# A change to a kernel

A Trainium2 kernel in raw Bass. Each change is traced through the code before it is run; then its result is given, and at the end why.

## The inputs

From the reference program:

~~~python
kernel_name = 'mk_vit_tower_d1_tok_img1024_r4_e47d9e'
~~~

The reference program's inputs, by name, type and shape:

~~~text
x: float32 [64, 3, 96, 96]
L0_tok_cls_token: float32 [1, 1, 256]
L0_tok_cls_pos_embedding: float32 [1, 1, 256]
L0_tok_ln1_g: float32 [768]
L0_tok_ln1_b: float32 [768]
L0_tok_W: float32 [768, 256]
L0_tok_bias: float32 [256]
L0_tok_ln2_g: float32 [256]
L0_tok_ln2_b: float32 [256]
L0_attn_Wqkv: float32 [256, 768]
L0_attn_bqkv: float32 [768]
L0_attn_Wout: float32 [256, 256]
L0_attn_bout: float32 [256]
L0_ffn_W1: float32 [1024, 256]
L0_ffn_b1: float32 [1024]
L0_ffn_W2: float32 [256, 1024]
L0_ffn_b2: float32 [256]
~~~

## The kernel

This version passes the check below. Parts that the changes do not touch are left out, as marked.

~~~python
from contextlib import ExitStack
import numpy as np
import concourse.bass as bass
from concourse import mybir
ALU = mybir.AluOpType
ACT = mybir.ActivationFunctionType
AX = mybir.AxisListType
F32 = mybir.dt.float32
BF16 = mybir.dt.bfloat16
B, CH, IMG, PS = 64, 3, 96, 16
HP = IMG // PS
TOK = HP * HP + 1
D = 256
NH, HD = 16, 16
F = 1024
PD = CH * PS * PS
KP = PD // 128
# ... lines 18 to 31 stand in the diff
MAGIC = 12582912.0
QB = 127.0
NW = F * D
def head_order():
    return [4 * r + 2 * c + e for c in range(2) for r in range(4) for e in range(2)]
def shape_constants():
    token = np.minimum(128 * np.arange(NT + 1)[None, :] + np.arange(128)[:, None], B * TOK - 1)
    pos = (token % TOK).astype(np.float32)
    inv = (1.0 / np.float32(10000.0) ** (np.arange(0, HD, 2, dtype=np.float32) / np.float32(HD))).astype(np.float32)
# ... lines 41 to 61 left out
def live(t, n):
    return not isinstance(t, int) or 0 <= t < n
# ... lines 64 to 71 left out
def vit_block(nc, a, out):
    with ExitStack() as ctx:
# ... lines 74 to 78 left out
        ident = tab[:, 0:128]
# ... lines 80 to 92 left out
        w1t = sb("w1t", [128, 2, F], BF16)
        w2t = sb("w2t", [128, 8, D], BF16)
# ... lines 95 to 109 left out
        wrc = sb("wrc", [128, 2])
        ximg = sb("ximg", [128, NT + 1, PD])
        h = sb("h", [128, NT + 1, D])
        qkT = sb("qkT", [128, 6, COLS])
        vsc = nc.dram_tensor("vsc", (COLS + 16, VROW), F32, kind="Internal").ap()
        def carve(region, layout):
            at, made = 0, []
            for shape, dt in layout:
                n = int(np.prod(shape)) // (2 if dt == BF16 else 1)
                part = region[:, at:at + n]
                at += n
                if dt == BF16:
                    part = part.bitcast(BF16)
                if len(shape) > 1:
                    names = "abc"[:len(shape)]
                    sizes = {k: int(z) for k, z in zip(names, shape)}
                    part = part.rearrange(f"p ({' '.join(names)}) -> p {' '.join(names)}", **sizes)
                made.append(part)
            assert at <= region.shape[1], (at, region.shape)
            return made
        early = qkT[:, :, :].rearrange("p m c -> p (m c)")
        w_raw, offs, brow, bhi, bres, bmid = carve(early, [
            ([KP, D], F32), ([7 * D], F32), ([D], F32), ([4 * D], BF16), ([4 * D], F32), ([4 * D], BF16)])
        cls0, cls1, b2n, qko = (offs[0:K3, a * D:b * D] for a, b in ((0, 1), (1, 2), (2, 3), (4, 7)))
        bfix = offs[:, 3 * D:4 * D]
        pix = ximg[:, :, :].rearrange("p t n -> p (t n)")
        GPX = 6 * PD
        w1, w2 = carve(pix[:, 0:GPX], [([2, F], F32), ([8, D], F32)])
# ... lines 138 to 147 stand in the diff
            "cset g1_done mrow crow y_off bmix b_hi b_res b_mid b_done wg_done hot_done "
# ... lines 149 to 157 stand in the diff
        ).split()
        S = {n: sem(n) for n in names}
        ld_x = [sem(f"ld_x{t}") for t in range(NT + 1)]
        def cols(canvas, t, n):
            return canvas[:, :, bass.ds(128 * t, n)]
        def spread_row(v, n, parts=128):
            return bass.AP(v.tensor, v.offset, [[0, parts], [1, n]])
        def two(name, shape, dt=F32):
            return [sb(f"{name}{u}", shape, dt) for u in range(2)]
        xT = two("xT", [128, KP, 128])
        st = two("st", [128, 4, 6])
        mv = two("mv", [128, 4, 2])
        rs = two("rs", [128, 4])
# ... lines 171 to 177 stand in the diff
        def rows(t):
            return RL if isinstance(t, int) and t == NT else 128
        def war(eng, s, t, behind=2):
            if not isinstance(t, int) or t >= behind:
                eng.wait_ge(S[s], t - behind + 1)
# ... lines 183 to 185 left out
        ps_xT = bass.AP(ps, 0, [[4096, 128], [128, KP], [1, 128]])
        ps_mean = ps[:, 6, 0:D]
        ps_off = ps[:, 7, 0:D]
        def ps_y(u):
            return ps[:, 2 + u, 0:D]
        ps_pos = ps[:, 4, 0:D]
        ps_hT = ps[:, 5, 0:D].rearrange("p (k c) -> p k c", k=2)
        ps_v = ps[:, 5, D:2 * D]
        def qk_bank(t):
            if t % 2 == 0 or t <= NT - LAG + 1:
                return 6
            return 4 if t == NT - 1 else 1
# ... lines 198 to 214 stand in the diff
        ps_n2T = bass.AP(ps, 2048, [[4096, 128], [128, 8], [1, 128]])
        def ps_e(u):
            return ps[:, 6 + u, 0:D]
        block = ctx.enter_context(nc.Block())
        @block.sync
        def _(sp):
            def load_x(t):
                n = rows(t)
                sp.dma_start(ximg[0:n, t, :], a["x"][128 * t:128 * t + n, :]).then_inc(ld_x[t], 16)
            w_rows = a["W"].rearrange("(k p) n -> p k n", p=128)
            sp.dma_start(w_raw[:, 0:3, :], w_rows[:, 0:3, :]).then_inc(S["ld_w0"], 16)
            sp.dma_start(w_raw[:, 3:6, :], w_rows[:, 3:6, :]).then_inc(S["ld_w1"], 16)
            sp.wait_ge(S["ld_w0"], 16)
            load_x(0)
            load_x(1)
            sp.wait_ge(S["ld_offs"], 16)
            load_x(2)
            load_x(3)
            sp.dma_start(w_o[:], a["Wo"].rearrange("(k p) n -> p k n", p=128)).then_inc(S["ld_o"], 16)
            sp.dma_start(offs[0:112, 4 * D:7 * D], spread_row(a["offsets"][4 * D:7 * D], 3 * D, 112)).then_inc(S["ld_rows"], 16)
            load_x(4)
            load_x(5)
            sp.dma_start(w_qk[:], a["Wqk"].rearrange("(k p) n -> p k n", p=128)).then_inc(S["ld_qk"], 16)
            load_x(6)
            sp.dma_start(w_v[:], a["Wv"].rearrange("(k p) n -> p k n", p=128)).then_inc(S["ld_v"], 16)
            load_x(7)
            sp.dma_start(tab[:, FTAB:NTAB], a["table"][:, FTAB:NTAB]).then_inc(S["ld_rot"], 16)
            load_x(8)
            sp.dma_start(wide[:, D:2 * D + F], spread_row(a["rows"][D:2 * D + F], D + F)).then_inc(S["ld_wide"], 16)
            for t in range(9, NT + 1):
                load_x(t)
# ... lines 246 to 262 stand in the diff
            for t in range(NT):
# ... lines 264 to 274 stand in the diff
                sp.wait_ge(S["e_out"], t + 1)
                n = rows(t)
                sp.dma_start(flat_out[128 * t:128 * t + n, :], ob[t % 2][0:n, :]).then_inc(S[f"stored{t % 2}"], 16)
            sp.wait_ge(S["stored0"], 16 * (NT // 2 + 1))
            sp.wait_ge(S["stored1"], 16 * (NT // 2))
        @block.tensor
        def _(pe):
            def weight_means():
                pe.wait_ge(S["g1_done"], 1)
                for k in range(KP):
                    if k % 3 == 0:
                        pe.wait_ge(S[f"ld_w{k // 3}"], 16)
                    mm = pe.matmul(ps_mean, bass.AP(g1s, k, [[KP, 128], [0, 128]]), w_raw[:, k, :],
                                   start=(k == 0), stop=(k == KP - 1))
                mm.then_inc(S["mrow"], 1)
            def patch_offset():
                for k in range(KP):
                    mm = pe.matmul(ps_off, bass.AP(byp, k, [[2 * KP + 2, 128], [0, 128]]), w_raw[:, k, :],
                                   start=(k == 0), stop=(k == KP - 1))
                mm.then_inc(S["crow"], 1)
            def out_offset():
                pe.wait_ge(S["ld_o"], 16)
                for k in range(2):
                    mm = pe.matmul(ps[0:K3, 7, 0:D], bass.AP(byp, 2 * KP + k, [[2 * KP + 2, 128], [0, K3]]),
                                   w_o[:, k, :], start=(k == 0), stop=(k == 1))
                mm.then_inc(S["orow"], 1)
# ... lines 301 to 303 left out
            def turn_pixels(t):
# ... lines 305 to 309 left out
                for k in range(KP):
                    mm = pe.transpose(ps_xT[:, k, 0:n], ximg[0:n, t, 128 * k:128 * k + 128], ident[0:n, 0:n])
                mm.then_inc(S["x_turned"], 1)
            def patch_product(t):
                pe.wait_ge(S["x_evac"], t + 1)
                war(pe, "y_scaled", t)
                if t == 16:
                    pe.wait_ge(S["w_rc"], 1)
                n, dst = rows(t), ps_y(t % 2)
                for k in range(KP):
                    if t == 0:
                        pe.wait_ge(S["wg_done"], k + 1)
                    mm = pe.matmul(dst[0:n, :], xT[t % 2][:, k, 0:n], w_in[:, k, :], start=(k == 0),
                                   stop=(k == KP - 1))
                mm.then_inc(S["y_ready"], 1)
# ... lines 325 to 330 left out
            def value_product(t):
# ... lines 332 to 336 left out
                for k in range(2):
                    mm = pe.matmul(ps_v[0:n, :], hnT[t % HB][:, k, 0:n], w_v[:, k, :], start=(k == 0), stop=(k == 1))
                mm.then_inc(S["v_ready"], 1)
            def turn_h(t):
# ... lines 341 to 344 left out
                for k in range(2):
                    mm = pe.transpose(ps_hT[:, k, 0:n], hn[t % 2][0:n, 128 * k:128 * k + 128], ident[0:n, 0:n])
                mm.then_inc(S["h_turned"], 1)
            def qk_product(t):
# ... lines 349 to 357 left out
                n, dst = rows(t), ps_qk(t)
                for k in range(2):
                    pe.matmul(dst[0:n, :], hnT[t % HB][:, k, 0:n], w_qk[:, k, :], start=(k == 0), stop=False)
                add_rows(dst[0:n, :], t, QK_ROWS).then_inc(S["qk_ready"], 1)
            def turn_qk(t):
# ... lines 363 to 365 left out
                for k in range(4):
                    mm = pe.transpose(ps_qkT[:, k, 0:n], qa[t % 2][0:n, 128 * k:128 * k + 128], ident[0:n, 0:n])
                mm.then_inc(S["qk_turned"], 1)
# ... lines 369 to 381 left out
            def patch_step(s):
                if live(s - LAG - 2, NT + 1):
                    turn_qk(s - LAG - 2)
                if live(s - 1, NT + 1):
                    if s == 15:
                        weight_total()
                    patch_product(s - 1)
                if live(s, NT + 1):
                    turn_pixels(s)
                if live(s - LAG, NT + 1):
                    qk_product(s - LAG)
                    value_product(s - LAG)
                if live(s - 4, NT + 1):
                    turn_h(s - 4)
                if live(s - 2, NT + 1):
                    position_rows(s - 2)
            pe.wait_ge(S["cset"], 1)
            for i in range(9):
                pe.matmul(ps[:, 7, 0:128], onesf[:, :], onesf[:, :], start=True, stop=True)
# ... lines 401 to 403 left out
            for s in range(1, LAG):
                early_step(s)
            for s in range(LAG, NT + LAG - 1):
                patch_step(s)
            def scores(p):
# ... lines 409 to 484 stand in the diff
                    pe.matmul(ps_z[0:n, :], qkT[:, k, 128 * t:128 * t + n], w_o[:, k, :], start=(k == 0), stop=False)
                add_rows(ps_z[0:n, :], t, O_ROWS).then_inc(S["z_ready"], 1)
            def turn_n(t):
                pe.wait_ge(S["r_rnd"], t + 1)
                war(pe, "n_evac", t, 1)
                n = rows(t)
                for k in range(2):
                    mm = pe.transpose(ps_nT[:, k, 0:n], hn[t % 2][0:n, 128 * k:128 * k + 128], ident[0:n, 0:n])
                mm.then_inc(S["n_turned"], 1)
            def up(t):
# ... lines 495 to 497 left out
                for j in range(2):
                    for k in range(2):
                        mm = pe.matmul(ps_f[0:n, 512 * j:512 * j + 512], nT[t % 2][:, k, 0:n],
                                       w1t[:, k, 512 * j:512 * j + 512], start=(k == 0), stop=(k == 1))
                mm.then_inc(S["f_ready"], 1)
            def turn_hidden(t):
# ... lines 504 to 506 left out
                for k in range(8):
                    mm = pe.transpose(ps_n2T[:, k, 0:n], hd[t % 3][0:n, 128 * k:128 * k + 128], ident[0:n, 0:n])
                mm.then_inc(S["f_turned"], 1)
            def down(t):
# ... lines 511 to 513 left out
                for k in range(8):
                    mm = pe.matmul(ps_e(t % 2)[0:n, :], n2T[t % 2][:, k, 0:n], w2t[:, k, :], start=(k == 0),
                                   stop=(k == 7))
                mm.then_inc(S["e_ready"], 1)
            def ffn_step(s):
                if live(s, NT + 1):
                    out_product(s)
                if live(s - 3, NT + 1):
                    turn_n(s - 3)
                if live(s - 8, NT + 1):
                    down(s - 8)
                if live(s - 6, NT + 1):
# ... lines 526 to 544 stand in the diff
            v.memset(onesf[:, :], 1.0).then_inc(S["cset"], 1)
            v.memset(nhalf[:, :], -0.5).then_inc(S["cset"], 1)
            v.memset(ones_c[:, :], 1.0)
            v.memset(steps_of[:, :, :], 1.0)
            v.memset(less_magic[:, :], -MAGIC)
            v.memset(magic[:, :], MAGIC).then_inc(S["m_set"], 1)
            def htile(t):
                return h[:, :, :].rearrange("p t d -> p (t d)")[:, bass.ds(D * t, D)]
# ... lines 553 to 567 left out
            def y_scale(t):
# ... lines 569 to 573 left out
                v.scalar_tensor_tensor(out=ymid[t % 2][0:n, :], in0=ps_y(t % 2)[0:n, :], scalar=rs[t % 2][0:n, 0:1],
                                       in1=yoff[0:n, :], op0=ALU.mult, op1=ALU.add).then_inc(S["y_scaled"], 1)
# ... lines 576 to 588 left out
            def y_centre(t):
                n = rows(t)
                v.scalar_tensor_tensor(out=ymid[t % 2][0:n, :], in0=ymid[t % 2][0:n, :], scalar=mv[t % 2][0:n, 1, 0:1],
                                       in1=g2[0:n, :], op0=ALU.subtract, op1=ALU.mult).then_inc(S["y_mid"], 1)
            def h_first(t):
# ... lines 594 to 597 left out
                v.scalar_tensor_tensor(out=h[0:n, t, :], in0=ymid[t % 2][0:n, :], scalar=rs[t % 2][0:n, 1:2],
                                       in1=ps_pos[0:n, :], op0=ALU.mult, op1=ALU.add).then_inc(S["h_ready"], 1)
# ... lines 600 to 620 left out
            v.tensor_scalar(g1s[:, :], g1, 1.0 / PD, None, ALU.mult).then_inc(S["g1_done"], 1)
# ... lines 622 to 635 left out
            v.tensor_tensor(cls0, cls0, cls1, ALU.add).then_inc(S["bmix"], 1)
            v.wait_ge(S["ld_pe"], 16)
            v.scalar_tensor_tensor(out=b2n, in0=b2n, scalar=tcol(patch_o), in1=tab[0:K3, pe_o:pe_o + D],
                                   op0=ALU.mult, op1=ALU.add).then_inc(S["bmix"], 1)
            v.wait_ge(S["bmix"], 2)
            v.scalar_tensor_tensor(out=brow[0:K3, :], in0=cls0, scalar=tcol(cls_o), in1=b2n,
                                   op0=ALU.mult, op1=ALU.add).then_inc(S["bmix"], 1)
# ... lines 643 to 645 left out
            leave_out(bres[0:K3, py], bhi[0:K3, py], 0, brow[0:K3, :]).then_inc(S["b_res"], 1)
# ... lines 647 to 649 left out
            leave_out(pos_rows[:, py], bmid[0:K3, py], 1, bres[0:K3, py]).then_inc(S["b_done"], 1)
# ... lines 651 to 661 left out
            def rotate_sin(t):
# ... lines 663 to 666 left out
                v.tensor_tensor(qb[u][0:n, :].rearrange("p (h a i) -> p h a i", a=2, i=HD // 2), turned, sinb,
                                ALU.mult).then_inc(S["qk_rot"], 1)
            v.wait_ge(S["ld_g2"], 16)
            def weight_scales():
                v.wait_ge(S["w_tot"], 1)
                v.tensor_scalar(wsc[:, :], ps_w, 1.0 / NW, EPS, ALU.mult, ALU.max).then_inc(S["w_sc"], 1)
                v.wait_ge(S["w_sc"], 1)
                v.reciprocal(wrc[:, :], wsc[:, :]).then_inc(S["w_rc"], 1)
            def patch_step(s):
                if live(s - 3, NT + 1):
                    h_first(s - 3)
                if live(s - LAG - 1, NT + 1):
                    rotate_cos(s - LAG - 1)
                if live(s - 3, NT + 1):
                    h_stats(s - 3)
                if live(s - LAG - 1, NT + 1):
                    rotate_sin(s - LAG - 1)
                if live(s - 3, NT + 1):
                    h_mean(s - 3)
                if live(s - 2, NT + 1) and s > 2:
                    y_scale(s - 2)
                if live(s - 3, NT + 1):
                    h_var(s - 3)
                if s == 16:
                    weight_scales()
                if live(s - 1, NT + 1) and s > 2:
                    pixel_stats(s - 1)
                if live(s - 2, NT + 1) and s > 2:
                    y_stats(s - 2)
                if live(s - 1, NT + 1) and s > 2:
                    pixel_mean(s - 1)
                if live(s - 2, NT + 1) and s > 2:
                    y_mean(s - 2)
                    y_var(s - 2)
                if live(s - 1, NT + 1) and s > 2:
                    pixel_var(s - 1)
                if live(s - 2, NT + 1):
                    y_centre(s - 2)
            for s in range(2, NT + LAG):
                patch_step(s)
                if s == 5:
                    v.wait_ge(S["ld_rows"], 16)
                    v.wait_ge(S["orow"], 1)
                    v.tensor_tensor(qko[:, 2 * D:3 * D], ps[0:K3, 7, 0:D], qko[:, 2 * D:3 * D], ALU.add).then_inc(S["bmix"], 1)
                if s == 6:
                    v.wait_ge(S["b_hi"], 2)
                    leave_out(bres[0:K3, qo], bhi[0:K3, qo], 0, qko).then_inc(S["b_res"], 1)
                if s == 8:
# ... lines 715 to 755 stand in the diff
                v.tensor_tensor(h[0:n, t, :], ps_z[0:n, :], h[0:n, t, :], ALU.add).then_inc(S["r_sum"], 1)
            def token_stats(t):
                v.wait_ge(S["r_sum"], t + 1)
                n = rows(t)
                v.bn_stats(st[t % 2][0:n, 0, :], h[0:n, t, :]).then_inc(S["r_stat"], 1)
            def token_mean(t):
                v.wait_ge(S["r_stat"], t + 1)
                war(v, "r_norm", t)
                n = rows(t)
                v.bn_aggr(mv[t % 2][0:n, 3, :], st[t % 2][0:n, 0, :]).then_inc(S["r_aggr"], 1)
            def largest(x, c, src, t, j, before):
# ... lines 767 to 777 left out
            def steps_per_unit(j):
                v.wait_ge(S["q_xs"], j + 1)
                v.reciprocal(sc[j % 8][:, 4:6], sc[j % 8][:, 2:4]).then_inc(S["q_rc"], 1)
            def hidden_sum(t):
# ... lines 782 to 787 left out
                v.scalar_tensor_tensor(out=hd[t % 3][0:n, :], in0=ps_f[0:n, :], scalar=sc[t % 8][0:n, 6:7],
                                       in1=fb1[0:n, :], op0=ALU.mult, op1=ALU.add).then_inc(S["f_sum"], 1)
            def finish(t):
# ... lines 791 to 797 left out
                v.scalar_tensor_tensor(out=ob[u][0:n, :], in0=ps_e(u)[0:n, :], scalar=sc[(t + 3) % 8][0:n, 7:8],
                                       in1=h[0:n, t, :], op0=ALU.mult, op1=ALU.add).then_inc(S["e_out"], 1)
            def ffn_step(s):
                if live(s - 3, NT + 4) and s > 3:
                    step_sizes(s - 3)
                if live(s - 10, NT + 1):
                    finish(s - 10)
                if live(s - 3, NT + 4) and s > 3:
                    steps_per_unit(s - 3)
                if live(s - 1, NT + 1):
                    token_stats(s - 1)
                if live(s - 5, NT + 1):
                    largest("f", 1, hd[(s - 5) % 3], s - 5, s - 2, "f_gelu")
                if live(s - 4, NT + 1):
                    hidden_sum(s - 4)
                if live(s - 1, NT + 1):
                    token_mean(s - 1)
                if live(s - 2, NT + 1):
                    largest("r", 0, hn[(s - 2) % 2], s - 2, s - 2, "r_norm")
# ... lines 817 to 834 stand in the diff
        def _(act):
            act.dma_start(byp[:], a["by_partition"]).then_inc(S["ld_byp"], 16)
            act.dma_start(tab[:, 0:pe_o], a["table"][:, 0:pe_o]).then_inc(S["ld_tab"], 16)
# ... lines 838 to 842 left out
            def pixels_out(t):
                act.wait_ge(S["x_turned"], t + 1)
                war(act, "y_ready", t)
                n = rows(t)
                act.activation(xT[t % 2][:, :, 0:n], ps_xT[:, :, 0:n], ACT.Copy).then_inc(S["x_evac"], 1)
            def h_normal(t):
                act.wait_ge(S["h_nmr"], t + 1)
                war(act, "h_turned", t)
# ... lines 851 to 853 left out
            def h_out(t):
                act.wait_ge(S["h_turned"], t + 1)
                war(act, "v_ready", t, HB)
                n = rows(t)
                act.activation(hnT[t % HB][:, :, 0:n], ps_hT[:, :, 0:n], ACT.Copy).then_inc(S["h_canvas"], 1)
            def values_out(t):
# ... lines 860 to 870 stand in the diff
                act.wait_ge(S["qk_turned"], t + 1)
                if t == 0:
                    act.wait_ge(S["b_done"], 2)
                n = rows(t)
                at0 = 128 * t
                act.activation(qkT[:, 0:2, at0:at0 + n], ps_qkT[:, 0:2, 0:n], ACT.Copy)
                for e in range(2):
                    ins = act.activation(qkT[:, 2 + 2 * e:4 + 2 * e, at0:at0 + n], ps_qkT[:, 2:4, 0:n], ACT.Copy,
                                         scale=tab[:, pmask_o + e:pmask_o + e + 1])
                ins.then_inc(S["qk_canvas"], 1)
            def patch_step(s):
                if s < LAG:
                    pixels_out(s)
                if live(s - 5, NT + 1):
                    h_out(s - 5)
                if live(s - LAG - 1, NT + 1):
                    values_out(s - LAG - 1)
                if live(s - 3, NT + 1):
                    h_normal(s - 3)
                if live(s - LAG - 2, NT + 1):
                    qk_out(s - LAG - 2)
                if live(s, NT + 1) and s >= LAG:
                    pixels_out(s)
# ... lines 894 to 896 left out
            act.wait_ge(S["bmix"], 3)
            act.activation(bhi[0:K3, py], brow[0:K3, :], ACT.Copy).then_inc(S["b_hi"], 1)
# ... lines 899 to 905 stand in the diff
                    act.activation(bhi[0:K3, qo], qko, ACT.Copy).then_inc(S["b_hi"], 1)
                if s == 7:
                    act.wait_ge(S["b_res"], 2)
                    act.activation(bmid[0:K3, qo], bres[0:K3, qo], ACT.Copy).then_inc(S["b_mid"], 1)
                if s == 11:
                    act.wait_ge(S["ld_f1"], 16)
                    act.activation(w1t[:, :, :], w1[:, :, :], ACT.Abs, accum_out=wabs[:, 0:1]).then_inc(S["w_abs"], 1)
                if s == 13:
# ... lines 914 to 949 stand in the diff
                war(act, "f_ready", t)
                n = rows(t)
                act.activation(nT[t % 2][:, :, 0:n], ps_nT[:, :, 0:n], ACT.Identity, bias=less_magic[:, :]
# ... lines 953 to 962 left out
            def hidden_out(t):
                act.wait_ge(S["f_turned"], t + 1)
                war(act, "e_ready", t)
# ... lines 966 to 968 left out
            def ffn_step(s):
                if live(s - 2, NT + 1):
                    gelu(s - 2)
                if live(s - 3, NT + 1):
                    hidden_rounded(s - 3)
                if live(s - 4, NT + 1):
# ... lines 975 to 981 stand in the diff
            pool.wait_ge(S["cset"], 2)
            def inverse_root(i, t, u, ready, done):
# ... lines 984 to 987 left out
            def add_rotated(t):
                u = t % 2
                pool.wait_ge(S["qk_rot"], t + 1)
                n = rows(t)
                pool.tensor_tensor(qa[u][0:n, :], qa[u][0:n, :], qb[u][0:n, :], ALU.add).then_inc(S["qk_sum"], 1)
            def leave_class(t):
                pool.wait_ge(S["y_root"], t + 1)
                n = rows(t)
                pool.tensor_tensor(rs[t % 2][0:n, 1:2], rs[t % 2][0:n, 1:2], tab[0:n, tile_o + t:tile_o + t + 1],
                                   ALU.mult).then_inc(S["y_rstd"], 1)
            def shift(i, c, t, ready, done):
                pool.wait_ge(S[ready], t + 1)
                n = rows(t)
                pool.tensor_scalar(nmr[t % 2][0:n, i:i + 1], mv[t % 2][0:n, c, 0:1], rs[t % 2][0:n, c:c + 1], -1.0,
                                   ALU.mult, ALU.mult).then_inc(S[done], 1)
            def patch_step(s):
                if live(s - 3, NT + 1):
                    inverse_root(2, s - 3, (s - 3) % 2, "h_var", "h_rstd")
                    shift(1, 2, s - 3, "h_rstd", "h_nmr")
                if live(s - LAG - 1, NT + 1):
                    add_rotated(s - LAG - 1)
                if live(s - 2, NT + 1):
                    inverse_root(1, s - 2, s % 2, "y_var", "y_root")
                    leave_class(s - 2)
                if live(s - 1, NT + 1) and s > 2:
                    inverse_root(0, s - 1, (s - 1) % 2, "x_var", "x_rstd")
            def hot_columns(b0, b1):
                pool.tensor_scalar(hot[:, TOK * b0:TOK * b1].rearrange("p (b t) -> p b t", t=TOK),
                                   bass.AP(tab, hot_o, [[NTAB, K3], [0, b1 - b0], [1, TOK]]), 1.0, None, ALU.mult
# ... lines 1017 to 1021 left out
            for s in range(2, NT + 3):
                if s <= 16:
# ... lines 1024 to 1051 stand in the diff
                n = rows(t)
                pool.tensor_tensor(h[0:n, t, :], h[0:n, t, :], fb2[0:n, :], ALU.add).then_inc(S["r_bias"], 1)
            def token_shift(t):
                pool.wait_ge(S["r_rstd"], t + 1)
                war(pool, "r_norm", t)
                n = rows(t)
                pool.tensor_scalar(nms[t % 2][0:n, :], mv[t % 2][0:n, 3, 0:1], rs[t % 2][0:n, 3:4], -1.0,
                                   ALU.mult, ALU.mult).then_inc(S["r_nmr"], 1)
            def tokens_normal(t):
                pool.wait_ge(S["r_nmr"], t + 1)
                war(pool, "n_turned", t)
                n = rows(t)
                pool.tensor_scalar(hn[t % 2][0:n, :], h[0:n, t, :], rs[t % 2][0:n, 3:4], nms[t % 2][0:n, :],
                                   ALU.mult, ALU.add).then_inc(S["r_norm"], 1)
            def tokens_rounded(t):
                pool.wait_ge(S["q_rc"], t + 1)
                n = rows(t)
                pool.tensor_scalar(hn[t % 2][0:n, :], hn[t % 2][0:n, :], sc[t % 8][0:n, 4:5], MAGIC,
                                   ALU.mult, ALU.add).then_inc(S["r_rnd"], 1)
# ... lines 1071 to 1075 left out
            def rescale(j):
                pool.wait_ge(S["q_xs"], j + 1)
                pool.tensor_tensor(sc[j % 8][:, 6:8], sc[j % 8][:, 2:4], wsc[:, :], ALU.mult).then_inc(S["q_dsc"], 1)
            def ffn_step(s):
                if live(s, NT + 1):
                    token_var(s)
                    inverse_root(3, s, s % 2, "r_var", "r_rstd")
                    token_shift(s)
                if live(s - 1, NT + 1):
                    tokens_rounded(s - 1)
                if live(s - 2, NT + 1):
                    add_down_offset(s - 2)
                if live(s, NT + 1):
# ... lines 1089 to 1095 stand in the diff
       ("Wqk", (D, 2 * D)), ("Wv", (D, D)), ("Wo", (D, D)), ("W1", (D, F)), ("W2", (F, D)))
def kernel(x, L0_tok_cls_token, L0_tok_cls_pos_embedding, L0_tok_ln1_g, L0_tok_ln1_b, L0_tok_W, L0_tok_bias,
           L0_tok_ln2_g, L0_tok_ln2_b, L0_attn_Wqkv, L0_attn_bqkv, L0_attn_Wout, L0_attn_bout, L0_ffn_W1,
# ... lines 1099 to 1132 left out
~~~

## The check

Each version is built for the chip and then run in the instruction-level simulator with its race detector on. The run must end, and the outputs must be finite and agree with the reference within bounds. A version can fail by a data race, a semaphore race, a deadlock, NaN or inf, wrong values, a read of memory that it has not written, or a refusal by the build. The simulator fills memory that was never written with NaN and refuses most reads of bytes that still belong to an earlier tile.

## Change 1, to the kernel above

~~~diff
--- before.py
+++ after.py
@@ -18,14 +18,11 @@
 NT = B * TOK // 128
 RL = B * TOK - 128 * NT
 COLS = B * TOK
-NP = B // 2
-PW = 2 * TOK
+NG = (B + 2) // 3
 K3 = 3 * TOK
-SPAN = 64 + TOK
-V3 = 3 * TOK
-VW = HD + 1
+PW = K3
 HC = NH // 2
-VROW = 2 * HC * VW
+VROW = 2 * D
 LAG = 9
 HB = LAG - 3
 EPS = 1e-5
@@ -138,10 +135,10 @@
         *hd, n2T0, n2T1 = carve(pix[:, 0:GPX], 3 * [([F], F32)] + 2 * [([8, 128], BF16)])
         n2T = (n2T0, n2T1)
         later = carve(pix[:, GPX:NT * PD], 2 * [
-            ([NH, 64], F32), ([HC, 2, TOK], F32), ([NH], F32), ([NH], F32), ([2, 128], BF16), ([D], F32)]
-            + 4 * [([D], F32)] + 4 * [([2, 2, HC * VW], F32)])
-        pr, pT, mx, rec, nT, ob = zip(later[:6], later[6:12])
-        at, vb = later[12:16], later[16:20]
+            ([HC, PW], F32), ([NH], F32), ([NH], F32), ([NH], F32), ([2, 128], BF16), ([D], F32)]
+            + 4 * [([NH, 64], F32)] + 3 * [([3, D], F32)])
+        pT, mx, tot, rec, nT, ob = zip(later[:6], later[6:12])
+        pr, vb = later[12:16], later[16:19]
         ps = ctx.enter_context(nc.psum_tensor("ps", [128, 8, 512], F32))
         names = (
             "apart ld_tab ld_pe ld_rot ld_w0 ld_w1 ld_byp ld_offs ld_rows ld_g2 ld_wide ld_qk ld_v ld_o ld_f1 ld_f2 "
@@ -149,9 +146,9 @@
             "x_stat x_aggr x_var x_rstd x_turned x_evac y_ready y_scaled pos_ready y_stat y_aggr y_var y_root y_rstd y_mid h_ready "
             "h_stat h_aggr h_var h_rstd h_nmr h_norm h_turned h_canvas qk_ready qk_rot qk_sum qk_turned qk_canvas "
             "w_abs w_tot w_sc w_rc w_q w_done "
-            "orow v_ready v_evac v_ones v_stored0 v_stored1 v_zero p_zero vb0 vb1 vb2 vb3 "
-            "a_init s_ready s_max s_sub s_exp p_turned4 p_turned5 p_evac4 p_evac5 "
-            "o_ready o_rec o_norm o_turned o_canvas "
+            "orow v_ready v_evac v_blank v_stored0 v_stored1 v_zero p_zero vb0 vb1 vb2 "
+            "s_ready s_max s_sub s_exp s_tot s_rec s_norm p_turned4 p_turned5 p_evac4 p_evac5 "
+            "o_ready o_canvas "
             "m_set z_ready r_sum r_stat r_aggr r_var r_rstd r_nmr r_norm r_amax r_rnd r_bias n_turned "
             "n_evac f_ready f_sum f_gelu f_amax q_xs q_rc q_dsc f_rnd f_turned f_evac e_ready e_out "
             "stored0 stored1"
@@ -171,7 +168,7 @@
         nmr = two("nmr", [128, 2])
         ymid = two("ymid", [128, D])
         hnT = [sb(f"hnT{u}", [128, 2, 128]) for u in range(HB)]
-        vt = two("vt", [128, 2, HC, VW])
+        vt = two("vt", [128, 2, HC, 2, HD])
         hn = two("hn", [128, D])
         qa = two("qa", [128, 2 * D])
         qb = two("qb", [128, 2 * D])
@@ -198,17 +195,19 @@
         def ps_qk(t):
             return ps[:, qk_bank(t), :]
         ps_qkT = ps[:, 7, :].rearrange("p (k c) -> p k c", k=4)
-        ps_s = bass.AP(ps, 0, [[4096, 128], [512, 4], [TOK, 4], [1, TOK]])
+        def images(p):
+            return min(3, B - 3 * p)
+        def score_rows(p):
+            return 128 if images(p) == 3 else TOK
+        def ps_s(p):
+            return bass.AP(ps, 0, [[4096, score_rows(p)], [512, 4], [TOK, 4], [1, TOK]])
         ps_w = ps[:, 2, D:D + 2]
-        O_AT = NH * VW
-        def ps_pT(b):
-            return bass.AP(ps, 512 * b, [[4096, 128], [128, 4], [64, 2], [1, TOK]])
-        def ps_aT(u):
-            return bass.AP(ps, 512 * (6 + u) + O_AT, [[4096, 128], [SPAN, 2], [64, 2], [1, TOK]])
-        def ps_o(u):
-            return ps[0:SPAN, 6 + u, 0:NH * VW].rearrange("p (h c) -> p h c", c=VW)
+        def ps_pT(p, b):
+            return bass.AP(ps, 512 * b, [[4096, 128], [128, 4], [1, TOK * images(p)]])
+        def ps_out(u):
+            return ps[:, 6 + u, 0:2 * PW].rearrange("p (m c) -> p m c", m=2)
         def tiles_of(p):
-            return (PW * p + PW - 1) // 128 + 1
+            return (PW * p + score_rows(p) - 1) // 128 + 1
         ps_z = ps[:, 0, 0:D]
         ps_nT = ps[:, 1, 0:D].rearrange("p (k c) -> p k c", k=2)
         ps_f = bass.AP(ps, 1024, [[4096, 128], [1, F]])
@@ -246,17 +245,17 @@
             def store_values(t):
                 n = 128 if t < NT else RL + 16
                 sp.wait_ge(S["v_evac"], t + 1)
-                sp.dma_start(vsc[128 * t:128 * t + n, :], vt[t % 2][0:n, :, :, :].rearrange("p e g c -> p (e g c)")
+                sp.dma_start(vsc[128 * t:128 * t + n, :], vt[t % 2][0:n, :, :, :, :].rearrange("p e g a c -> p (e g a c)")
                              ).then_inc(S[f"v_stored{t % 2}"], 16)
             def load_values(p):
-                if p < 4:
+                if p < 3:
                     sp.wait_ge(S["v_zero"], p + 1)
                 else:
-                    sp.wait_ge(S["o_ready"], p - 3)
+                    sp.wait_ge(S["o_ready"], p - 2)
+                k = images(p)
                 for e in range(2):
-                    src = bass.AP(vsc.tensor, PW * p * VROW + e * HC * VW,
-                                  [[VROW, 48], [TOK * VROW, 2], [1, HC * VW]])
-                    sp.dma_start(vb[p % 4][64 * e:64 * e + 48, :, e, :], src).then_inc(S[f"vb{p % 4}"], 16)
+                    src = bass.AP(vsc.tensor, PW * p * VROW + e * D, [[VROW, 48], [TOK * VROW, k], [1, D]])
+                    sp.dma_start(vb[p % 3][64 * e:64 * e + 48, 0:k, :], src).then_inc(S[f"vb{p % 3}"], 16)
             sp.wait_ge(S["y_scaled"], 6)
             sp.dma_start(w1[:], a["W1"].rearrange("(k p) n -> p k n", p=128)).then_inc(S["ld_f1"], 16)
             sp.dma_start(w2[:], a["W2"].rearrange("(k p) n -> p k n", p=128)).then_inc(S["ld_f2"], 16)
@@ -264,11 +263,11 @@
                 store_values(t)
             sp.wait_ge(S["v_stored0"], 16 * (NT // 2))
             sp.wait_ge(S["v_stored1"], 16 * (NT // 2))
-            for p in range(4):
+            for p in range(3):
                 load_values(p)
             store_values(NT)
             sp.wait_ge(S["v_stored0"], 16 * (NT // 2 + 1))
-            for p in range(4, NP):
+            for p in range(3, NG):
                 load_values(p)
             flat_out = out.rearrange("b t d -> (b t) d")
             for t in range(NT + 1):
@@ -409,76 +408,66 @@
                 pe.wait_ge(S["qk_canvas"], tiles_of(p))
                 war(pe, "s_sub", p, 1)
                 for c in range(2):
-                    for r in range(4):
-                        for i in range(2):
-                            at0 = PW * p + TOK * i
-                            rhs = bass.AP(qkT, qkT[32 * r:32 * r + 32, 2 + c, at0:at0 + TOK].offset,
+                    for i in reversed(range(images(p))):
+                        row0, row1 = ((0, TOK), (0, 2 * TOK), (64, 128))[i]
+                        for r in range(4):
+                            rhs = bass.AP(qkT, qkT[32 * r:32 * r + 32, 2 + c, PW * p + TOK * i:PW * p + TOK * i + TOK].offset,
                                           [[6 * COLS, 32], [2 * COLS, 2], [1, TOK]])
-                            dst = ps[64 * i:64 * i + TOK, r, 2 * TOK * c:2 * TOK * c + 2 * TOK]
+                            dst = ps[row0:row1, r, 2 * TOK * c:2 * TOK * c + 2 * TOK]
                             mm = pe.matmul(dst.rearrange("p (e t) -> p e t", e=2),
-                                           qkT[32 * r:32 * r + 32, c, at0:at0 + TOK], rhs, start=True, stop=True)
+                                           qkT[32 * r:32 * r + 32, c, PW * p + row0:PW * p + row1], rhs,
+                                           start=True, stop=True)
                 mm.then_inc(S["s_ready"], 1)
-            def turn_probs(p, b):
-                pe.wait_ge(S["s_exp"], p + 1)
-                war(pe, f"p_evac{b}", p, 1)
-                for g in range(4):
-                    at0 = 2 * 64 * (4 * (b - 4) + g)
-                    flat = pr[p % 2][:, :, :].rearrange("p h t -> p (h t)")
-                    mm = pe.transpose(ps[:, b, 128 * g:128 * g + 128], flat[:, at0:at0 + 128], ident)
-                mm.then_inc(S[f"p_turned{b}"], 1)
-            def turn_out(p):
-                pe.wait_ge(S["o_norm"], p + 1)
-                for m in range(2):
-                    at0 = O_AT + SPAN * m
-                    mm = pe.transpose(ps[:, 6 + p % 2, at0:at0 + SPAN], at[p % 4][0:SPAN, 128 * m:128 * m + 128],
-                                      ident[0:SPAN, 0:SPAN])
-                mm.then_inc(S["o_turned"], 1)
+            def turn_probs(p):
+                pe.wait_ge(S["s_norm"], p + 1)
+                n = score_rows(p)
+                flat = pr[p % 4][:, :, :].rearrange("p h t -> p (h t)")
+                for b in (4, 5):
+                    war(pe, f"p_evac{b}", p, 1)
+                    for g in range(4):
+                        at0 = 2 * 64 * (4 * (b - 4) + g)
+                        mm = pe.transpose(ps[:, b, 128 * g:128 * g + n], flat[0:n, at0:at0 + 128], ident[0:n, 0:n])
+                    mm.then_inc(S[f"p_turned{b}"], 1)
             def attend(p):
                 war(pe, "o_canvas", p)
-                if p < 2:
-                    pe.wait_ge(S["a_init"], p + 1)
+                if p == 0:
+                    pe.wait_ge(S["qk_rot"], NT + 1)
+                if p == 1:
+                    pe.wait_ge(S["qk_canvas"], NT + 1)
                 pe.wait_ge(S["p_evac4"], p + 1)
                 pe.wait_ge(S["p_evac5"], p + 1)
-                pe.wait_ge(S[f"vb{p % 4}"], 32 * (p // 4 + 1))
-                for g in range(HC):
-                    for i in range(2):
-                        rhs = vb[p % 4][:, i, :, VW * g:VW * g + VW]
-                        dst = ps[64 * i:64 * i + TOK, 6 + p % 2, 2 * VW * g:2 * VW * g + 2 * VW]
-                        mm = pe.matmul(dst.rearrange("p (e c) -> p e c", e=2), pT[p % 2][:, g, i, :], rhs,
-                                       start=True, stop=True)
+                pe.wait_ge(S[f"vb{p % 3}"], 32 * (p // 3 + 1))
+                for m in range(2):
+                    for i in range(images(p)):
+                        for c in range(4):
+                            g = 4 * m + c
+                            mm = pe.matmul(ps_out(p % 2)[32 * c:32 * c + 32, m, TOK * i:TOK * i + TOK],
+                                           vb[p % 3][:, i, 2 * HD * g:2 * HD * g + 2 * HD],
+                                           pT[p % 2][:, g, TOK * i:TOK * i + TOK], start=True, stop=True)
                 mm.then_inc(S["o_ready"], 1)
             def attention_step(s):
-                if live(s, NP):
-                    scores(s)
-                if live(s - 3, NP):
-                    turn_out(s - 3)
-                if live(s - 2, NP):
-                    attend(s - 2)
-                if live(s - 1, NP):
-                    turn_probs(s - 1, 4)
-                    turn_probs(s - 1, 5)
+                scores(s)
+                attend(s - 4)
+                turn_probs(s - 3)
             pe.wait_ge(S["y_scaled"], NT + 1)
             pe.wait_ge(S["qk_rot"], NT - 2)
             scores(0)
             patch_step(NT + LAG - 1)
+            scores(1)
             patch_step(NT + LAG)
-            scores(1)
+            scores(2)
             patch_step(NT + LAG + 1)
+            scores(3)
             pe.wait_ge(S["qk_rot"], NT)
             pe.wait_ge(S["h_ready"], NT + 1)
             pe.wait_ge(S["v_evac"], NT + 1)
-            turn_probs(0, 4)
-            turn_probs(0, 5)
+            turn_probs(0)
             patch_step(NT + LAG + 2)
-            scores(2)
-            attend(0)
-            turn_probs(1, 4)
-            turn_probs(1, 5)
-            for s in range(3, NP):
+            for s in range(4, NG):
                 attention_step(s)
             pe.wait_ge(S["ld_o"], 16)
             def out_product(t):
-                pe.wait_ge(S["o_canvas"], min(NP, (128 * t + 127) // PW + 1))
+                pe.wait_ge(S["o_canvas"], min(NG, (128 * t + 127) // PW + 1))
                 war(pe, "r_sum", t, 1)
                 n = rows(t)
                 for k in range(2):
@@ -526,19 +515,21 @@
                     turn_hidden(s - 6)
                 if live(s - 3, NT + 1):
                     up(s - 3)
-            pe.wait_ge(S["s_sub"], NP)
+            pe.wait_ge(S["s_sub"], NG)
             out_product(0)
-            turn_out(NP - 3)
-            attend(NP - 2)
-            turn_probs(NP - 1, 4)
-            turn_probs(NP - 1, 5)
+            attend(NG - 4)
+            turn_probs(NG - 3)
             out_product(1)
-            turn_out(NP - 2)
-            attend(NP - 1)
+            attend(NG - 3)
+            turn_probs(NG - 2)
             out_product(2)
-            turn_out(NP - 1)
+            attend(NG - 2)
             pe.wait_ge(S["w_done"], 2)
-            for s in range(3, NT + 9):
+            ffn_step(3)
+            turn_probs(NG - 1)
+            ffn_step(4)
+            attend(NG - 1)
+            for s in range(5, NT + 9):
                 ffn_step(s)
         @block.vector
         def _(v):
@@ -715,41 +706,34 @@
                     v.wait_ge(S["b_mid"], 2)
                     leave_out(pos_rows[:, qo], bmid[0:K3, qo], 1, bres[0:K3, qo]).then_inc(S["b_done"], 1)
             def soften(p):
-                u = p % 2
+                u, n = p % 2, score_rows(p)
                 v.wait_ge(S["s_ready"], p + 1)
-                v.tensor_reduce(mx[u][:, :].rearrange("p (r h) -> p r h", r=4), ps_s, AX.X, ALU.max
+                v.tensor_reduce(mx[u][0:n, :].rearrange("p (r h) -> p r h", r=4), ps_s(p), AX.X, ALU.max
                                 ).then_inc(S["s_max"], 1)
                 v.wait_ge(S["s_max"], p + 1)
-                war(v, "p_turned5", p)
-                v.tensor_tensor(pr[u][:, :, 0:TOK].rearrange("p (r h) t -> p r h t", r=4), ps_s,
-                                mx[u][:, :].rearrange("p (r h) -> p r h", r=4).unsqueeze(3)
-                                .to_broadcast([128, 4, 4, TOK]), ALU.subtract).then_inc(S["s_sub"], 1)
-            def normalise(p):
-                u = p % 2
-                v.wait_ge(S["o_ready"], p + 1)
-                v.reciprocal(rec[u][0:SPAN, :].unsqueeze(2), ps_o(u)[:, :, HD:VW]).then_inc(S["o_rec"], 1)
-                v.wait_ge(S["o_rec"], p + 1)
-                war(v, "o_turned", p, 4)
-                v.tensor_tensor(at[p % 4][0:SPAN, :].rearrange("p (h c) -> p h c", c=HD), ps_o(u)[:, :, 0:HD],
-                                rec[u][0:SPAN, :].unsqueeze(2).to_broadcast([SPAN, NH, HD]), ALU.mult
-                                ).then_inc(S["o_norm"], 1)
-            def attention_step(s):
-                if live(s - 3, NP):
-                    normalise(s - 3)
-                if live(s, NP):
-                    soften(s)
+                war(v, "p_turned5", p, 4)
+                v.tensor_tensor(pr[p % 4][0:n, :, 0:TOK].rearrange("p (r h) t -> p r h t", r=4), ps_s(p),
+                                mx[u][0:n, :].rearrange("p (r h) -> p r h", r=4).unsqueeze(3)
+                                .to_broadcast([n, 4, 4, TOK]), ALU.subtract).then_inc(S["s_sub"], 1)
+            def totals(p):
+                u, n = p % 2, score_rows(p)
+                v.wait_ge(S["s_exp"], p + 1)
+                v.tensor_reduce(tot[u][0:n, :], pr[p % 4][0:n, :, 0:TOK], AX.X, ALU.add).then_inc(S["s_tot"], 1)
+                v.wait_ge(S["s_tot"], p + 1)
+                war(v, "s_norm", p)
+                v.reciprocal(rec[u][0:n, :], tot[u][0:n, :]).then_inc(S["s_rec"], 1)
             v.wait_ge(S["p_zero"], 1)
-            attention_step(0)
+            soften(0)
             patch_step(NT + LAG)
+            totals(0)
+            soften(1)
             patch_step(NT + LAG + 1)
-            v.wait_ge(S["qk_rot"], NT + 1)
-            v.memset(ps[:, 6, 0:NH * VW], 1.0).then_inc(S["a_init"], 1)
-            attention_step(1)
-            attention_step(2)
-            v.wait_ge(S["qk_canvas"], NT + 1)
-            v.memset(ps[:, 7, 0:NH * VW], 1.0).then_inc(S["a_init"], 1)
-            for s in range(3, NP):
-                attention_step(s)
+            totals(1)
+            soften(2)
+            for s in range(3, NG):
+                soften(s)
+                totals(s - 1)
+            totals(NG - 1)
             def residual(t):
                 v.wait_ge(S["z_ready"], t + 1)
                 n = rows(t)
@@ -817,18 +801,15 @@
                 if live(s, NT + 1):
                     residual(s)
             residual(0)
-            normalise(NP - 3)
             token_stats(0)
             token_mean(0)
             residual(1)
-            normalise(NP - 2)
             token_stats(1)
             token_mean(1)
             largest("r", 0, hn[0], 0, 0, "r_norm")
             step_sizes(0)
             residual(2)
             steps_per_unit(0)
-            normalise(NP - 1)
             for s in range(3, NT + 11):
                 ffn_step(s)
         @block.scalar
@@ -860,11 +841,11 @@
                 act.wait_ge(S["v_ready"], t + 1)
                 act.wait_ge(S["h_turned"], min(t + HB, NT + 1))
                 if t < 2:
-                    act.wait_ge(S["v_ones"], 1)
+                    act.wait_ge(S["v_blank"], 1)
                 else:
                     act.wait_ge(S[f"v_stored{t % 2}"], 16 * (t // 2))
                 n = rows(t)
-                act.activation(vt[t % 2][0:n, :, :, 0:HD],
+                act.activation(bass.AP(vt[t % 2], 0, [[VROW, n], [D + HD, 2], [2 * HD, HC], [1, HD]]),
                                ps_v[0:n, :].rearrange("p (g e d) -> p e g d", e=2, d=HD), ACT.Copy
                                ).then_inc(S["v_evac"], 1)
             def qk_out(t):
@@ -899,7 +880,7 @@
             act.wait_ge(S["b_res"], 1)
             act.activation(bmid[0:K3, py], bres[0:K3, py], ACT.Copy).then_inc(S["b_mid"], 1)
             pixels_out(2)
-            for s in range(3, NT + LAG + 1):
+            for s in range(3, NT + LAG):
                 patch_step(s)
                 if s == 5:
                     act.wait_ge(S["bmix"], 4)
@@ -914,36 +895,40 @@
                     act.wait_ge(S["ld_f2"], 16)
                     act.activation(w2t[:, :, :], w2[:, :, :], ACT.Abs, accum_out=wabs[:, 1:2]).then_inc(S["w_abs"], 1)
             def attended_out(p):
-                act.wait_ge(S["o_turned"], p + 1)
-                at0 = PW * p
-                act.activation(qkT[:, 0:2, at0:at0 + PW].rearrange("p m (i t) -> p m i t", i=2), ps_aT(p % 2), ACT.Copy
+                act.wait_ge(S["o_ready"], p + 1)
+                n = TOK * images(p)
+                act.activation(qkT[:, 0:2, PW * p:PW * p + n], ps_out(p % 2)[:, :, 0:n], ACT.Copy
                                ).then_inc(S["o_canvas"], 1)
-            def probs_out(p, b):
-                act.wait_ge(S[f"p_turned{b}"], p + 1)
+            def probs_out(p):
                 war(act, "o_ready", p)
-                g0 = 4 * (b - 4)
-                act.activation(pT[p % 2][:, g0:g0 + 4, :, :], ps_pT(b), ACT.Copy).then_inc(S[f"p_evac{b}"], 1)
+                for b in (4, 5):
+                    act.wait_ge(S[f"p_turned{b}"], p + 1)
+                    g0 = 4 * (b - 4)
+                    act.activation(pT[p % 2][:, g0:g0 + 4, 0:TOK * images(p)], ps_pT(p, b), ACT.Copy
+                                   ).then_inc(S[f"p_evac{b}"], 1)
             def exponentials(p):
                 act.wait_ge(S["s_sub"], p + 1)
-                x = pr[p % 2][:, :, 0:TOK]
+                x = pr[p % 4][0:score_rows(p), :, 0:TOK]
                 act.activation(x, x, ACT.Exp, scale=HD ** -0.5).then_inc(S["s_exp"], 1)
             def attention_step(s):
-                if live(s - 3, NP):
-                    attended_out(s - 3)
-                if live(s - 1, NP):
-                    probs_out(s - 1, 4)
-                    probs_out(s - 1, 5)
-                if live(s, NP):
-                    exponentials(s)
-            attention_step(0)
+                attended_out(s - 4)
+                probs_out(s - 3)
+                exponentials(s)
+            exponentials(0)
+            patch_step(NT + LAG)
+            exponentials(1)
             patch_step(NT + LAG + 1)
-            attention_step(1)
+            exponentials(2)
+            probs_out(0)
             patch_step(NT + LAG + 2)
-            for s in range(2, NP + 1):
+            exponentials(3)
+            for s in range(4, NG):
                 attention_step(s)
             act.preload_act_table(ACT.Gelu)
-            attended_out(NP - 2)
-            attended_out(NP - 1)
+            for p in range(NG - 4, NG - 2):
+                attended_out(p)
+                probs_out(p + 1)
+            attended_out(NG - 2)
             act.wait_ge(S["m_set"], 1)
             def n_out(t):
                 act.wait_ge(S["n_turned"], t + 1)
@@ -975,7 +960,11 @@
                     hidden_out(s - 4)
                 if live(s, NT + 1):
                     n_out(s)
-            for s in range(NT + 5):
+            ffn_step(0)
+            probs_out(NG - 1)
+            ffn_step(1)
+            attended_out(NG - 1)
+            for s in range(2, NT + 5):
                 ffn_step(s)
         @block.gpsimd
         def _(pool):
@@ -1024,28 +1013,43 @@
                     hot_columns(4 * s - 1, min(B, 4 * s + 3))
                 if s == 6:
                     for u in range(2):
-                        ins = pool.memset(vt[u][:, :, :, :], 1.0)
-                    ins.then_inc(S["v_ones"], 1)
+                        ins = pool.memset(vt[u][:, :, :, :, :], 0.0)
+                    ins.then_inc(S["v_blank"], 1)
                 patch_step(s)
+            def ternary(i, part):
+                wf, wt = ((w1, w1t), (w2, w2t))[i]
+                pool.wait_ge(S["w_rc"], 1)
+                if part == 0:
+                    pool.tensor_scalar(wf[:, :, :], wf[:, :, :], wrc[:, i:i + 1], MAGIC, ALU.mult, ALU.add
+                                       ).then_inc(S["w_q"], 1)
+                if part == 1:
+                    pool.wait_ge(S["w_q"], 2 * i + 1)
+                    pool.tensor_scalar(wf[:, :, :], wf[:, :, :], -MAGIC, 1.0, ALU.add, ALU.mult).then_inc(S["w_q"], 1)
+                if part == 2:
+                    pool.wait_ge(S["w_q"], 2 * i + 2)
+                    pool.tensor_scalar(wt[:, :, :], wf[:, :, :], 1.0, -1.0, ALU.min, ALU.max).then_inc(S["w_done"], 1)
+            def normalise(p):
+                u, n = p % 2, score_rows(p)
+                pool.wait_ge(S["s_rec"], p + 1)
+                x = pr[p % 4][0:n, :, 0:TOK]
+                pool.tensor_tensor(x, x, rec[u][0:n, :].unsqueeze(2).to_broadcast([n, NH, TOK]), ALU.mult
+                                   ).then_inc(S["s_norm"], 1)
             pool.wait_ge(S["y_scaled"], NT)
-            for u in range(2):
+            for u in range(4):
                 ins = pool.memset(pr[u][:, :, TOK:64], 0.0)
             ins.then_inc(S["p_zero"], 1)
-            for u in range(4):
-                pool.memset(vb[u][:, :, :, :], 0.0).then_inc(S["v_zero"], 1)
+            for u in range(3):
+                pool.memset(vb[u][:, :, :], 0.0).then_inc(S["v_zero"], 1)
                 patch_step(NT + 3 + u)
-            for s in range(NT + 7, NT + LAG + 2):
-                patch_step(s)
-            def ternary(i, wf, wt):
-                pool.wait_ge(S["w_rc"], 1)
-                pool.tensor_scalar(wf[:, :, :], wf[:, :, :], wrc[:, i:i + 1], MAGIC, ALU.mult, ALU.add
-                                   ).then_inc(S["w_q"], 1)
-                pool.wait_ge(S["w_q"], 2 * i + 1)
-                pool.tensor_scalar(wf[:, :, :], wf[:, :, :], -MAGIC, 1.0, ALU.add, ALU.mult).then_inc(S["w_q"], 1)
-                pool.wait_ge(S["w_q"], 2 * i + 2)
-                pool.tensor_scalar(wt[:, :, :], wf[:, :, :], 1.0, -1.0, ALU.min, ALU.max).then_inc(S["w_done"], 1)
-            ternary(0, w1, w1t)
-            ternary(1, w2, w2t)
+            for j in range(6):
+                if j < LAG - 6:
+                    patch_step(NT + 6 + j)
+                ternary(j // 3, j % 3)
+            patch_step(NT + LAG)
+            normalise(0)
+            patch_step(NT + LAG + 1)
+            for p in range(1, NG - 1):
+                normalise(p)
             pool.wait_ge(S["ld_wide"], 16)
             def add_down_offset(t):
                 pool.wait_ge(S["r_norm"], t + 1)
@@ -1089,7 +1093,9 @@
                     tokens_normal(s)
                 if live(s - 1, NT + 4):
                     rescale(s - 1)
-            for s in range(NT + 5):
+            ffn_step(0)
+            normalise(NG - 1)
+            for s in range(1, NT + 5):
                 ffn_step(s)
 _IN = (("x", (B * TOK, PD)), ("table", (128, NTAB)), ("W", (PD, D)),
        ("by_partition", (128, 2 * KP + 2)), ("offsets", (7 * D,)), ("rows", (2 * D + F,)),
~~~

### Trace

1. The diff, in order.
- Constants: NG = 22, PW = K3 = 111, VROW = 512. NP, SPAN, V3 and VW go.
- Carve of `pix[:, GPX:NT*PD]`: four `pr`, three `vb`, new `tot`; `at` goes.
- Semaphores: `v_blank`, `s_tot`, `s_rec`, `s_norm` added; `a_init`, `o_rec`, `o_norm`, `o_turned`, `v_ones`, `vb3` removed.
- `vt` becomes [128,2,8,2,16].
- PSUM views: `ps_s(p)` banks 0-3, `ps_pT(p,b)` banks 4-5, `ps_out(u)` banks 6-7.
- SP: store and load of values, with three slots.
- PE: `scores`, `turn_probs`, `attend`, prologue, epilogue.
- Vector: `soften`, `totals`. ACT: `values_out`, `probs_out`, `attended_out`, schedule. Pool: `ternary` in parts, `normalise`, schedule.

2. Space. TOK = 37, COLS = 2368, NT = 18, RL = 64. The later region has 12*768 = 9216 words. Each u takes 888+16+16+16+128+256 = 1320, so 2640; `pr` 4096; `vb` 2304. The sum is 9040, within the assert. `vt` grows by 2*240*4 = 1920 bytes; the SBUF total cannot be formed because allocations are left out.

3. `vb[2]` now covers region words 8272-9039, reaching pixel tiles 16 and 17. Does pool overwrite live pixels? `pool.wait_ge(S["y_scaled"], NT)` is 18, so `y_scale(17)` is done, and behind it the product, evacuation and transposes of tile 17 and its statistics. Tile 18 lies outside. Closed.

4. Scores, p = 0. i = 2 writes rows 64-127, then i = 1 rows 0-73, then i = 0 rows 0-36, all in the same columns. The final contents are rows 0-36 image 0, 37-73 image 1, 74-110 image 2, and 111-127 finite surplus queries. All 128 rows are written before `ps_s` reads them. The overwrites use `start=True`, and the Trainium skill (TensorE page) states that matmuls start and complete in program order. Row tile r always goes to bank r, so two row tiles never share a bank. Columns 0-147 are written and read. At p = 20 the queries end at 2220+128 = 2348 < 2368. At p = 21 there is one image and 37 rows in both writer and reader.

5. Surplus queries read columns of group p+1. `tiles_of` includes them: p = 1 gives (111+127)//128+1 = 2, p = 21 gives 19. `attended_out(p+1)` overwrites them only after `o_ready`, which follows `scores(p)` on PE.

6. Softmax slots. `soften(4)` waits `p_turned5` >= 1, so `turn_probs(0)` has read `pr[0]`. `totals(p)` waits `s_exp`, then `s_tot`, then `s_norm` >= p-1 before rewriting `rec[u]`. Is `tot[u]` rewritten while reciprocal(p-2) reads it? `soften(p)`, issued after that reciprocal, waits on its own `s_max`, and Vector is strict FIFO; that orders it. `normalise` waits `s_rec`, which stands behind both the exponentials and the row sum. Its operands are all in SBUF, so Pool may use them.

7. Turned probabilities. Heads occupy 64 columns each and `pr[..., 37:64]` is zeroed in all four slots before `p_zero`, which Vector awaits. Transposes write n columns, 128 or 37; `ps_pT` reads 111 or 37. Every word read was written.

8. Values. Output steps of `values_out` are [272, 32, 1]: e = 1 lands at 256+16, thus half a = 1. The other halves remain zero from the memset, ordered by `v_blank`. `src` at e*D fetches 256 columns for e. The product with `pT` partitions 64e+t gives rows 32c+16e+d, which is the former head order for `w_o`. Load p = 21 reads rows 2331-2378, below 2384; the last store covers 2304-2383, with `vt` rows 64-79 left finite by t = 16. `vb` partitions 48-63 and 112-127 stay zero.

9. `vb` reuse: load 3 waits `o_ready` >= 1, i.e. `attend(0)`. `attend(3)` waits 64 on `vb0`, and the second pair of DMAs starts only after the first 32 were consumed. Load 21 waits 19 and `attend(21)` waits 256. No partial count can satisfy these waits.

10. Banks 6 and 7. The removed `a_init` carried `qk_rot` 19 and `qk_canvas` 19. `attend(0)` and `attend(1)` now wait for these directly. `ps_out` reads [128,2,111], and all four 32-row quadrants, both m and 37*images columns are written. Reuse waits `o_canvas` >= p-1.

11. Start of the pipeline. PE: scores 0, step 26, scores 1, step 27, scores 2, step 28, scores 3, `turn_probs(0)`, step 29. Step 26 writes `qk_product(17)` to bank 4, and step 27 `qk_product(18)` to bank 6, apart from scores in banks 0-3; `qk_rot` >= 16 freed bank 1 from t = 15. `turn_probs(0)` follows waits for `qk_rot` 18, `h_ready` 19 and `v_evac` 19. Vector: soften 0, step 27, totals 0, soften 1, step 28, totals 1, soften 2. ACT: exp 0, 27, exp 1, 28, exp 2, probs 0, 29, exp 3. Pool: steps 24-26 amid the ternaries, 27, normalise 0, 28.

12. Is there a cycle? ACT 28 needs `qk_turned` 18 from PE 28, which needs scores 2, hence soften 1; Vector reaches it through totals 0 and exp 0. `turn_probs(0)` needs normalise 0, hence Pool 27 and Vector 27 only. PE 29 needs Pool 28, after normalise 0. Nothing points back in the printed waits.

13. Middle trip s = 10: PE scores 10 (needs soften 9), attend 6, turn 7. ACT attended 6, probs 7, exp 10. Soften 10 needs `p_turned5` >= 7, given by turn 6 at s = 9. `probs_out(7)` needs `o_ready` >= 6, attend 5. It advances.

14. End. The loop ends with attend 17 and turn 18; the epilogue gives 18-21 and 19-21 once each. ACT likewise. PE step 3 needs `r_rnd` 1 from Pool step 1, after normalise 21, whose totals 21 precede `residual(0)`. PE step 4 needs `n_evac` 2 from ACT step 1, which follows `probs_out(21)`, whose transposes precede step 4. `out_product(18)` waits `o_canvas` 22. `turn_hidden(0)` and `down(0)` come at steps 6 and 8, behind ACT work later than `attended_out(21)`.

15. Ternary parts: `w_q` counts 1, 2, 3, 4, waits 1, 2, 3, 4; `w_done` reaches 2. All pool steps 21-28 remain.

16. No fault is found. The riskiest new access is the overlapping write of rows 64-73 of the score banks, closed by the reversed loop and in-order PE writes. Remaining doubt lies in unseen lines (SBUF total, uses of removed constants) and the wider 32-row by 74-column matmul. The forecast is a pass.

Verdict before the run: it passes the check (chance of passing: 82 in 100).

### Result

The version passed the check. It also gave the right result on a Trainium2 chip.

## Why change 1 passed

A near version failed with a data race:

~~~text
PsumBankConflict: PSUM bank conflict (core 0): DVE READ(ps) and the earlier PE WRITE(ps) both use PSUM bank 0, partitions 64-95, and nothing orders them: the earlier instruction is PE instruction #488 and engine DVE is only synchronized with PE instructions through #478.
Prior Instruction I-1008 :  PE Matmult wait:S[qk_canvas]>=2 out=[dt.float32@ps_set+262400:[[4096, 64], [1, 74]]] in=[dt.float32@qkT_set+4921:[[14208, 32], [4736, 2], [1, 37]], dt.float32@qkT_set+175:[[14208, 32], [1, 64]]] start_tensor_calc=True stop_tensor_calc=True tile_size=(32, 64) tile_position=(0, 64) 
[cut]
~~~

From that version to this one:

~~~diff
--- before.py
+++ after.py
@@ -201,5 +201,5 @@
             return 128 if images(p) == 3 else TOK
         def ps_s(p):
-            return bass.AP(ps, 256 * (p % 2), [[4096, score_rows(p)], [512, 4], [TOK, 4], [1, TOK]])
+            return bass.AP(ps, 0, [[4096, score_rows(p)], [512, 4], [TOK, 4], [1, TOK]])
         ps_w = ps[:, 2, D:D + 2]
         def ps_pT(p, b):
@@ -407,5 +407,5 @@
             def scores(p):
                 pe.wait_ge(S["qk_canvas"], tiles_of(p))
-                war(pe, "s_sub", p)
+                war(pe, "s_sub", p, 1)
                 for c in range(2):
                     for i in reversed(range(images(p))):
@@ -414,6 +414,5 @@
                             rhs = bass.AP(qkT, qkT[32 * r:32 * r + 32, 2 + c, PW * p + TOK * i:PW * p + TOK * i + TOK].offset,
                                           [[6 * COLS, 32], [2 * COLS, 2], [1, TOK]])
-                            at0 = 256 * (p % 2) + 2 * TOK * c
-                            dst = ps[row0:row1, r, at0:at0 + 2 * TOK]
+                            dst = ps[row0:row1, r, 2 * TOK * c:2 * TOK * c + 2 * TOK]
                             mm = pe.matmul(dst.rearrange("p (e t) -> p e t", e=2),
                                            qkT[32 * r:32 * r + 32, c, PW * p + row0:PW * p + row1], rhs,
~~~

The easiest place to break was the handover of the score banks from PE to Vector. Both `ps_s(p)` and the `dst` in `scores` use columns from 0 of banks 0-3 for every group, and `soften(p)` reads them twice. The line that keeps this right is `war(pe, "s_sub", p, 1)`: for p >= 1 it makes `scores(p)` wait for `s_sub` >= p, so the subtract of group p-1 has finished.

The near version put odd groups at column 256 of the same banks and relaxed the wait to `war(pe, "s_sub", p)`, which asks nothing for p = 1. The blamed write starts at 262400 = 64*4096 + 256, reads queries at 175 = 111 + 64, and waits only for `qk_canvas` >= 2. That makes it `scores(1)`, i = 2, r = 0, c = 0. The DVE reader is not identified; likely it is one of the two `ps_s` reads in `soften(0)`.

The columns are disjoint, yet the bank and quadrant are shared. The message applies that rule, and the Trainium skill's PSUM page states the same: guard by bank and quadrant, not by address. That page reports collisions on trn2 even at disjoint columns; the near version on a chip is not run.

The trace in hindsight. The forecast was right. Steps 12 and 13 came nearest, with "scores 2, hence soften 1" and "scores 10 (needs soften 9)", but they used the wait only to test progress. No step closed the conflict between Vector and PE on banks 0-3, and step 16 named the overlapping rows 64-73 as the riskiest place instead.

The recount found one overstatement. Step 12 says that `turn_probs(0)` needs "Pool 27 and Vector 27 only", but `normalise(0)` also needs `totals(0)` and so `exponentials(0)`, and the printed wait for `v_evac` 19 before `turn_probs(0)` needs `values_out(18)` in ACT step 28. That step needs PE step 28, which is issued earlier, so the finding of no cycle stands. Step 14's "needs n_evac 2" rests on a left-out wait in `up`; the printed `war` in `turn_n(1)` asks only for 1.

The pass settles step 16's doubts about the SBUF total and removed constants. The chip run gave the right result with the 74-row score matmuls.

To carry over. When a PSUM buffer shared by PE and Vector is relaid or double-buffered, check that both copies do not share a bank and quadrant. If they do, the write and the read must be ordered, even at disjoint columns; here the writer waits for the reader's last access to the previous group.
